# A change to a kernel

A Trainium2 kernel in raw Bass. Each change is traced through the code before it is run; then its result is given, and at the end why.

## The inputs

The reference program's inputs, by name, type and shape:

~~~text
x: float32 [16, 256, 512]
ctx_2048: float32 [16, 256, 512]
L0_xattn_ssm_kernel: float32 [32, 512]
L0_xattn_D: float32 [32]
L0_ffn_router_w: float32 [512, 8]
L0_ffn_Wa: float32 [8, 512, 128]
L0_ffn_Wb: float32 [8, 128, 512]
~~~

## The kernel

This version passes the check below. Parts that the changes do not touch are left out, as marked.

~~~python
from contextlib import ExitStack
import concourse.bass as bass
from concourse import mybir
F32 = mybir.dt.float32
I32 = mybir.dt.int32
ALU = mybir.AluOpType
ACT = mybir.ActivationFunctionType
AX_X = mybir.AxisListType.X
P = 128
B = 16
HD = 8
H = 32
L = 512
NB = L // P
E = 8
RANK = 128
EPS = 1e-5
HUGE = 3.0e38
PAD = P + L
CH = HD * B
TAIL = 3 * B
D0 = 3 * CH
D4 = D0 + CH
REC = D4 + CH // 2
CREC = CH + TAIL
UNITS = [(0, 2 * CH), (2 * CH, REC)]
NU = NB * len(UNITS)
STRIP = TAIL + CH
W0 = 3 * STRIP
W4 = W0 + CH
WX = W4 + CH
WREC = WX + CH
SUMS = 4
HALVES = [slice(0, NB // 2), slice(NB // 2, NB)]
STEPS = 14
CHOSEN = 5
TAB, YTAB = 13, 18
YB = 3
QUAD = 4
NQ = H // QUAD
WINDOWS = [8, 8, 12, 4]
NW = len(WINDOWS)
FIRST = [sum(WINDOWS[:i]) for i in range(NW)]
TILES = [2 * n + E - 1 for n in WINDOWS]
TFIRST = [sum(TILES[:i]) for i in range(NW)]
NT = sum(TILES)
WBASE = [sum(E * (n + 1) for n in WINDOWS[:i]) for i in range(NW)]
SPARE = sum(E * (n + 1) for n in WINDOWS)
ROWS = (SPARE + E - 1) * P
MAXT = max(TILES)
XR = 4
GR = 2
MORE = 8
TR = 3
K_ID, K_UP, K_ONE = 0, P, 2 * P
K_PREF = 3 * P
K_INIT = K_PREF + E
K_THR = K_INIT + NW * E
K_TRIL = K_THR + E * sum(WINDOWS)
K_JUMP = K_TRIL + E * E
K_BASE = K_JUMP + NW * E
K_SUM = K_BASE + NW * E
K_K = K_SUM + P
K_ROW = K_K + MAXT
NK = K_ROW + MAXT
def window_of_tile(t):
    return max(i for i in range(NW) if TFIRST[i] <= t)
def window_of_head(h):
    return max(i for i in range(NW) if FIRST[i] <= h)
def last_head(win):
    return FIRST[win] + WINDOWS[win] - 1
def opens(win):
    return last_head(win) + 4
def positions(s):
    return 8 if s >= H else 4 if opens(1) <= s < opens(2) else 6
def plan():
    table, t, turned, back, s = [], 0, None, [], 0
    while t < NT or turned is not None or back:
        slot = []
        for p in range(positions(s)):
            if p % 2 == 0:
                fresh = t if t < NT and opens(window_of_tile(t)) <= s else None
                t += fresh is not None
                slot.append(("A", fresh, turned))
                back.append(turned)
            else:
                out = back.pop(0) if len(back) > 1 or fresh is None else None
                slot.append(("B", out, fresh))
                turned = fresh
                if out is None and back and back[0] is None:
                    back.pop(0)
        table.append(slot)
        s += 1
        back = [b for b in back if b is not None]
    return table
PLAN = plan()
SLOTS = len(PLAN)
def done_slot(win):
    last = TFIRST[win] + TILES[win] - 1
    return next(s for s in range(SLOTS) if any(kind == "B" and a == last for kind, a, b in PLAN[s]))
def gathers():
    table, s, j = [], 0, 0
    while j < H:
        some = []
        while j < H and len(some) < (1 if s <= H else 4) and done_slot(window_of_head(j)) < s:
            some.append(j)
            j += 1
        table.append(some)
        s += 1
    return table
GATHER = gathers()
END = max(SLOTS, len(GATHER)) + 2
EARLY = sum(len(some) for some in GATHER[:H + 1])
def buffer_of(h):
    return h % GR if h < EARLY else GR + (h - EARLY) % MORE
def uses_of(h):
    return len([j for j in range(h + 1) if buffer_of(j) == buffer_of(h)])
def fetched(s):
    return GATHER[s] if 0 <= s < len(GATHER) else []
def steps_at(s):
    return PLAN[s] if s < SLOTS else []
MOMENTS = {0: [4, 5], 1: [6, 7]} | {s: [s + 6] for s in range(2, H - 6)}
BATCHES = {1: (4, 8)} | {4 * b - 3: (4 * b, 4 * b + 4) for b in range(2, NQ)}
def batch_count(h):
    return 1 if h == 0 else 2 if h < 4 else 2 + h // 4
def build(nc, x_t, x_turned, c_t, c_flat, taps, skip, w_r, w_a, w_b, consts, out_t):
    padded = nc.dram_tensor("padded_taps", [H, PAD], F32, kind="Internal").ap()
    sorted_x = nc.dram_tensor("sorted_rows", [ROWS, L], F32, kind="Internal").ap()
    outputs_of = [nc.dram_tensor(f"outputs{i}", [TILES[i] * P, L], F32, kind="Internal").ap() for i in range(NW)]
    with ExitStack() as ctx:
        def sb(name, shape, dt=F32):
            return ctx.enter_context(nc.sbuf_tensor(name, shape, dt))
        def sem(name):
            return ctx.enter_context(nc.semaphore(name))
        def bank(name):
            return ctx.enter_context(nc.psum_tensor(name, [P, 512], F32))
        cst = sb("cst", [P, NK])
        ident, before_me, ones, less_sum = (cst[:, k:k + P] for k in (K_ID, K_UP, K_ONE, K_SUM))
        preference = cst[:, K_PREF:K_PREF + E]
        minus_half = sb("minus_half", [P, 4])
        zeros = sb("zeros", [P, P])
        wa, wb = sb("wa", [P, E, NB, RANK]), sb("wb", [P, E, L])
        wa_flat, wb_flat = wa[:].rearrange("p e c n -> p (e c n)"), wb[:].rearrange("p e n -> p (e n)")
        wr, wr_c = sb("wr", [P, NB, E]), sb("wr_centred", [P, NB, E])
        skips = sb("skips", [H, 1])
        x = sb("x", [P, H, L])
        c_in = sb("c_in", [P, 2, NB, CREC])
        toep = sb("toep", [P, 2, L])
# ... lines 149 to 153 left out
        strips = wt[:, :, 0:W0].rearrange("p n (d c) -> p n d c", d=3)
        kp = wt[0:H].rearrange("p n c -> p (n c)")[:, 0:PAD]
        x2t = sb("x2_turned", [P, NB, CH])
        junk = qn
# ... lines 158 to 162 left out
        red = sb("red", [P, 4, QUAD])
        masks = sb("masks", [P, 2, max(WINDOWS), E])
        both = sb("both", [P, QUAD, E])
        at = sb("at", [P, 2, QUAD, E])
# ... lines 167 to 170 left out
        scaled, ex = sb("scaled", [P, 2, QUAD]), sb("ex", [P, 2, QUAD])
        full = sb("full", [P, E * max(E, max(WINDOWS))])
        of_e, ends_sb = sb("of_e", [P, 4, E]), sb("ends_sb", [P, E])
        upto = full[:, 0:E * E]
# ... lines 175 to 178 left out
        xgt = sb("xg_turned", [P, L])
        hid = sb("hidden", [P, RANK])
        hidt = sb("hidden_turned", [P, 2, P])
        yo = sb("yo", [P, TR, L])
        got = sb("got", [P, GR, 2 * L])
        spare = [a[:].rearrange("p i n c -> p (i n c)")[:, k * 2 * L:(k + 1) * 2 * L] for a in (pair, qs) for k in range(MORE // 2)]
        fetched_to = [(got[:, i] if i < GR else spare[i - GR]).rearrange("p (k n) -> p k n", k=2) for i in range(GR + MORE)]
        y_ps = [bank(f"y{i}") for i in range(YB)]
        t_ps, m_ps = bank("t_ps"), bank("m_ps")
        xg_ps, h_ps, o_ps = bank("xg_ps"), bank("h_ps"), bank("o_ps")
        s_const, s_taps, s_padd, s_padw = sem("const_loaded"), sem("taps_loaded"), sem("padded_step"), sem("padded_written")
        s_wr, s_wa, s_wb = sem("router_loaded"), sem("wa_loaded"), sem("wb_loaded")
        s_x = [sem(f"x_loaded{i}") for i in range(8)]
        s_c = [sem(f"c_loaded{i}") for i in range(2)]
        s_t = [sem(f"toep_loaded{i}") for i in range(2)]
        s_xt = sem("x_turned_loaded")
        s_set, s_zero = sem("constants_set"), sem("zero_rows_written")
        s_mean, s_wrc = sem("router_mean"), sem("router_centred")
        s_mo1, s_dev1, s_ve1, s_rstd1, s_sh1 = (sem(n) for n in ("mean_steps1", "deviations1", "var_eps1", "rstd1_ready", "shift1_ready"))
        s_cr, s_cT, s_d0, s_prod = sem("c_row_loaded"), sem("c_less_sum"), sem("own_products"), sem("products")
        s_qn, s_qT, s_qev, s_qs = sem("q_normed"), sem("q_turned"), sem("q_evacuated"), sem("q_sums")
        s_y, s_wt, s_tail, s_sum = sem("conv_done"), sem("weighted_units"), sem("tails_copied"), sem("sum_steps")
        s_att, s_lg = sem("x2_back"), sem("logits")
        s_x2, s_mo2, s_dev2, s_ve2 = sem("x2_kept"), sem("mean_steps2"), sem("deviations2"), sem("var_eps2")
        s_rs2, s_sh2, s_nn0, s_nn, s_rl = (sem(n) for n in ("rstd2_ready", "shift2_ready", "length_part", "squared_length", "rlength_ready"))
        s_xn = sem("xn_ready")
        s_rt, s_rank, s_end = sem("routing_steps"), sem("ranks"), sem("window_ends")
        s_slot, s_arg, s_ex, s_share = sem("slots_ready"), sem("exp_argument"), sem("exp_done"), sem("shares_ready")
        s_tab = sem("table_steps")
        s_sc = [sem(f"rows_sent{i}") for i in range(XR)]
        s_xg = [sem(f"rows_loaded{i}") for i in range(TR)]
        s_tt, s_xe = sem("rows_turned"), sem("rows_evacuated")
        s_h, s_he, s_ht, s_hte = sem("hidden_made"), sem("hidden_evacuated"), sem("hidden_turned_up"), sem("hidden_turned_out")
        s_o, s_oe = sem("outputs_made"), sem("outputs_evacuated")
        s_yo = [sem(f"outputs_stored{i}") for i in range(TR)]
        s_g = [sem(f"outputs_fetched{i}") for i in range(GR + MORE)]
        s_got, s_part, s_fin, s_out = sem("slot_parts"), sem("first_share_added"), sem("head_finished"), sem("stored")
        block = ctx.enter_context(nc.Block())
        def shifted(a, lo):
            return bass.AP(a.tensor, a.offset + lo, [a.ap[0], a.ap[1], [B, 3], [1, CH]])
        def spaced(a, lo, step):
            return bass.AP(a.tensor, a.offset + lo, [a.ap[0], a.ap[1], [step, 3], [1, CH]])
        def repeated(a):
            return a.unsqueeze(2).to_broadcast([P, NB, 3, CH])
        def loaded(engine, ap, top):
            return nc.values_load_multi_w_load_instructions(
                ap, engines=[engine], min_val=0, max_val=top,
                skip_runtime_bounds_check_because="the table is made on the chip from counts that its regions hold")[1]
        def chunk_of(kind, win, k, n):
            lo = E + kind * MAXT + k
            return table[0:1, win % 2, lo:lo + n]
        @block.sync
        def _(sp):
            rows, ends = {}, {}
            no_row = zeros[:].unsqueeze(1).to_broadcast([P, NB, P])
            def load_x(h):
                sp.dma_start(x[:, h, :], x_t[h]).then_inc(s_x[h % 8], 16)
            def load_c(h):
                if h >= 2:
                    sp.wait_ge(s_prod, h - 1)
                sp.dma_start(c_in[:, h % 2], c_t[h].rearrange("p (n c) -> p n c", n=NB)).then_inc(s_c[h % 2], 16)
            def load_c_row(h):
                if h >= 1:
                    sp.wait_ge(s_cT, h)
                sp.dma_start(c_row[:], c_flat[h]).then_inc(s_cr, 16)
            def load_toeplitz(h):
                if h >= 2:
                    sp.wait_ge(s_y, NU * (h - 1))
                sp.dma_start(toep[:, h % 2, :], bass.AP(padded.tensor, h * PAD + 1, [[1, P], [1, L]])).then_inc(s_t[h % 2], 16)
            def load_x_turned(h):
                if h >= 1:
                    sp.wait_ge(s_sum, 2 * SUMS * h)
                sp.dma_start(wt[:, :, WX:WREC], x_turned[h]).then_inc(s_xt, 16)
            def clear_rows(win, e):
                if e == 0:
                    sp.wait_ge(s_tab, YTAB * win + TAB)
                    ends[win] = loaded(mybir.EngineType.SP, table[0:1, win % 2, 0:E], ROWS - P)
                sp.dma_start(sorted_x[bass.ds(ends[win][e], P), :].rearrange("p (n c) -> p n c", n=NB), no_row).then_inc(s_zero, 16)
            def open_window(win):
                for i in range(XR):
                    uses = len([h for h in range(last_head(win) + 1) if h % XR == i])
                    sp.wait_ge(s_sc[i], 32 * uses)
                sp.wait_ge(s_zero, 16 * (E - 1 + E * (win + 1)))
            def load_rows(t):
                win = window_of_tile(t)
                k = t - TFIRST[win]
                if k % 8 == 0:
                    some = loaded(mybir.EngineType.SP, chunk_of(0, win, k, min(8, TILES[win] - k)), ROWS - P)
                    for i, v in enumerate(some):
                        rows[t + i] = v
                if t >= TR:
                    sp.wait_ge(s_tt, t - TR + 1)
                sp.dma_start(xg[:, t % TR, :], sorted_x[bass.ds(rows[t], P), :]).then_inc(s_xg[t % TR], 16)
            def store_rows(t):
                sp.wait_ge(s_oe, t + 1)
                k = t - TFIRST[window_of_tile(t)]
                sp.dma_start(outputs_of[window_of_tile(t)][k * P:(k + 1) * P, :], yo[:, t % TR, :]).then_inc(s_yo[t % TR], 16)
            def store(h):
                sp.wait_ge(s_fin, h + 1)
                sp.dma_start(out_t[h], x[:, h, :]).then_inc(s_out, 16)
            sp.dma_start(kp[:, P:PAD], taps).then_inc(s_taps, 16)
            sp.dma_start(skips[:], skip).then_inc(s_taps, 16)
            load_x(0)
            sp.dma_start(cst[:], consts).then_inc(s_const, 16)
            load_c_row(0)
            load_c(0)
            load_x(1)
            load_c(1)
            sp.wait_ge(s_padd, 1)
            sp.dma_start(padded, kp).then_inc(s_padw, 16)
            load_x(2)
            load_x(3)
            sp.dma_start(wr[:], w_r.rearrange("(c p) e -> p c e", p=P)).then_inc(s_wr, 16)
            sp.wait_ge(s_padw, 16)
            load_toeplitz(0)
            load_c_row(1)
            load_x_turned(0)
            for h in range(4, 8):
                load_x(h)
            def weights(s):
                n = s - 3
                if 0 <= n < NB:
                    sp.dma_start(wa[:, :, n, :], w_a[:, n * P:(n + 1) * P, :].rearrange("e p n -> p e n")).then_inc(s_wa, 16)
                    part = slice(2 * n, 2 * n + 2)
                    sp.dma_start(wb[:, part], w_b[part].rearrange("e p n -> p e n")).then_inc(s_wb, 16)
                if s == 2:
                    sp.wait_ge(s_set, 2)
                    for k in range(E - 1):
                        sp.dma_start(sorted_x[(SPARE + k) * P:(SPARE + k + 1) * P, :].rearrange("p (n c) -> p n c", n=NB), no_row).then_inc(s_zero, 16)
            ahead = 0
            for s in range(END):
                if s + 1 < H:
                    load_toeplitz(s + 1)
                if s + 2 < H:
                    load_c(s + 2)
                if s + 8 < H:
                    load_x(s + 8)
                weights(s)
                for p, (kind, a, b) in enumerate(steps_at(s)):
                    if p == 2 and s + 2 < H:
                        load_c_row(s + 2)
                    if p == 1 and 1 <= s < H:
                        load_x_turned(s)
                    for win in range(NW):
                        if s == opens(win) - 1 and p < E // 2:
                            clear_rows(win, 2 * p)
                            clear_rows(win, 2 * p + 1)
                    if kind == "A" and a is not None:
                        while ahead < min(NT, a + TR + 1) and opens(window_of_tile(ahead)) <= s:
                            load_rows(ahead)
                            ahead += 1
                    if kind == "B" and a is not None:
                        store_rows(a)
                for h in fetched(s - 2):
                    store(h)
                for win in range(NW):
                    if opens(win) == s + 1:
                        open_window(win)
                turned = len([a for slot in PLAN[:s + 1] for kind, a, b in slot if kind == "A" and a is not None])
                while ahead < min(NT, turned + TR) and opens(window_of_tile(ahead)) <= s + 1:
                    load_rows(ahead)
                    ahead += 1
            sp.wait_ge(s_out, 16 * H)
        @block.gpsimd
        def _(pool):
            def power(out, base, done):
                n = out.shape[-1]
                nc.gpsimd.tensor_tensor(out, base, minus_half[:, 0:n], ALU.pow).then_inc(done, 1)
            def scale1(lo, hi, no):
                pool.wait_ge(s_ve1, no)
                power(rstd1[:, lo:hi], ve1[:, lo:hi], s_rstd1)
                pool.wait_ge(s_rstd1, no)
                nc.gpsimd.tensor_tensor(shift1[:, lo:hi], nmean1[:, lo:hi], rstd1[:, lo:hi], ALU.mult).then_inc(s_sh1, 1)
            def scale2(d):
                lo, hi = 2 * d, 2 * d + 2
                pool.wait_ge(s_ve2, d + 1)
                power(rstd2[:, lo:hi], ve2[:, lo:hi], s_rs2)
                pool.wait_ge(s_rs2, d + 1)
                nc.gpsimd.tensor_tensor(shift2[:, lo:hi], nmean2[:, lo:hi], rstd2[:, lo:hi], ALU.mult).then_inc(s_sh2, 1)
            def lengths(d):
                lo, hi = 2 * d, 2 * d + 2
                pool.wait_ge(s_nn, d + 1)
                power(rlen[:, lo:hi], nn2[:, lo:hi], s_rl)
            def scatter(q):
                pool.wait_ge(s_slot, q + 1)
                for h in range(QUAD * q, QUAD * q + QUAD):
                    pool.wait_ge(s_xn, h + 1)
                    for k in range(2):
                        nc.gpsimd.indirect_dma_start(sorted_x, bass.IndirectOffsetOnAxis(slot_of[:, k, h:h + 1], 0),
                                                     xn[:, h % XR, :], None).then_inc(s_sc[h % XR], 16)
            def fetch(h):
                win = window_of_head(h)
# ... lines 371 to 376 left out
                if h == EARLY:
                    pool.wait_ge(s_wt, NU * H)
                if uses_of(h) > 1:
                    pool.wait_ge(s_fin, max(j for j in range(h) if buffer_of(j) == i) + 1)
                for k in range(2):
                    nc.gpsimd.indirect_dma_start(fetched_to[i][:, k, :], None, outputs_of[win],
                                                 bass.IndirectOffsetOnAxis(out_of[:, k, h:h + 1], 0)).then_inc(s_g[i], 16)
            nc.gpsimd.memset(minus_half[:], -0.5).then_inc(s_set, 1)
            nc.gpsimd.memset(zeros[:], 0.0).then_inc(s_set, 1)
# ... lines 386 to 401 left out
        def _(act):
            count = {"mo1": 0, "dev1": 0, "dev2": 0}
            def q_out(h):
                act.wait_ge(s_qT, h + 1)
                if h >= 2:
                    act.wait_ge(s_wt, NU * (h - 1))
                src = t_ps[:].rearrange("p (n c) -> p n c", n=NB)
                nc.scalar.copy(qs[:, h % 2, :, D0:D4], src).then_inc(s_qev, 1)
                nc.scalar.copy(qs[:, h % 2, :, D4:D4 + TAIL], src[:, :, 0:TAIL]).then_inc(s_qev, 1)
            def copy_tails(h, i):
                half = HALVES[i]
                act.wait_ge(s_wt, NU * h + NU // 2 * (i + 1))
                nc.scalar.copy(strips[:, half, :, 0:TAIL], strips[:, half, :, CH:STRIP]).then_inc(s_tail, 1)
                nc.scalar.copy(wt[:, half, W4 + CH // 2:WX], wt[:, half, W4:W4 + CH // 2]).then_inc(s_tail, 1)
            def moments1(h, turned):
                act.wait_ge(s_x[h % 8], 16 * (h // 8 + 1))
                if turned:
                    act.wait_ge(s_qT, turned)
                if count["dev2"]:
                    act.wait_ge(s_dev2, count["dev2"])
                if h:
                    act.wait_ge(s_dev1, h)
                nc.scalar.activation(junk[:], x[:, h, :], ACT.Copy, accum_out=total1[:, h:h + 1]).then_inc(s_mo1, 1)
                act.wait_ge(s_mo1, 2 * h + 1)
                nc.scalar.mul(nmean1[:, h:h + 1], total1[:, h:h + 1], -1.0 / L).then_inc(s_mo1, 1)
                act.wait_ge(s_mo1, 2 * h + 2)
                nc.scalar.activation(junk[:], x[:, h, :], ACT.Square, bias=nmean1[:, h:h + 1], accum_out=dev1[:, h:h + 1])\
                    .then_inc(s_dev1, 1)
                count["dev1"] = h + 1
            def norm_q(h):
                act.wait_ge(s_sh1, batch_count(h))
                if h:
                    act.wait_ge(s_qT, h)
                act.wait_ge(s_dev1, count["dev1"])
                if count["dev2"]:
                    act.wait_ge(s_dev2, count["dev2"])
                nc.scalar.activation(qn[:], x[:, h, :], ACT.Identity, bias=shift1[:, h:h + 1], scale=rstd1[:, h:h + 1]).then_inc(s_qn, 1)
            def keep_x2(h):
                act.wait_ge(s_att, h + 1)
                act.wait_ge(s_qn, h + 1)
                nc.scalar.activation(x[:, h, :], t_ps[:], ACT.Copy, accum_out=total2[:, h:h + 1]).then_inc(s_x2, 1)
                act.wait_ge(s_x2, h + 1)
                nc.scalar.mul(nmean2[:, h:h + 1], total2[:, h:h + 1], -1.0 / L).then_inc(s_mo2, 1)
            def square_x2(h):
                act.wait_ge(s_mo2, h + 1)
                act.wait_ge(s_qT, min(h + 3, H))
                act.wait_ge(s_dev1, count["dev1"])
                if h:
                    act.wait_ge(s_dev2, h)
                nc.scalar.activation(junk[:], x[:, h, :], ACT.Square, bias=nmean2[:, h:h + 1], accum_out=dev2[:, h:h + 1])\
                    .then_inc(s_dev2, 1)
                count["dev2"] = h + 1
            def norm_x(h):
                act.wait_ge(s_sh2, h // 2 + 1)
                if h >= XR:
                    act.wait_ge(s_sc[h % XR], 32 * (h // XR))
                nc.scalar.activation(xn[:, h % XR, :], x[:, h, :], ACT.Identity, bias=shift2[:, h:h + 1], scale=rstd2[:, h:h + 1])\
                    .then_inc(s_xn, 1)
            def exponentials(q):
                act.wait_ge(s_arg, 2 * (q + 1))
                nc.scalar.activation(ex[:, 0], scaled[:, 1], ACT.Exp).then_inc(s_ex, 1)
            def rows_out(t):
                act.wait_ge(s_tt, t + 1)
                if t:
                    act.wait_ge(s_h, t)
                nc.scalar.copy(xgt[:], xg_ps[:]).then_inc(s_xe, 1)
            def hidden_out(t):
                act.wait_ge(s_h, t + 1)
                if t:
                    act.wait_ge(s_ht, t)
                nc.scalar.copy(hid[:], h_ps[:, 0:RANK]).then_inc(s_he, 1)
            def hidden_turned_out(t):
                act.wait_ge(s_ht, t + 1)
                if t >= 2:
                    act.wait_ge(s_o, t - 1)
                nc.scalar.copy(hidt[:, t % 2, :], h_ps[:, RANK:RANK + P]).then_inc(s_hte, 1)
            def outputs_out(t):
                act.wait_ge(s_o, t + 1)
                if t >= TR:
                    act.wait_ge(s_yo[t % TR], 16 * (t // TR))
                nc.scalar.copy(yo[:, t % TR, :], o_ps[:]).then_inc(s_oe, 1)
            def evacuate(s, p):
                if p >= len(steps_at(s)):
                    return
                kind, a, b = PLAN[s][p]
                if kind == "A":
                    if a is not None:
                        rows_out(a)
                    if b is not None:
                        hidden_turned_out(b)
                else:
                    if a is not None:
                        outputs_out(a)
                    if b is not None:
                        hidden_out(b)
            moments1(0, 0)
            norm_q(0)
            for h in range(1, 4):
                moments1(h, 1)
            q_out(0)
            norm_q(1)
            for s in range(END):
                if 1 <= s <= H:
                    copy_tails(s - 1, 1)
                evacuate(s, 0)
                duo = (s - 3) // 2 if s % 2 and 0 <= (s - 3) // 2 < H // 2 else None
                if duo is not None:
                    norm_x(2 * duo)
                evacuate(s, 1)
                if duo is not None:
                    norm_x(2 * duo + 1)
                if s + 1 < H:
                    q_out(s + 1)
                evacuate(s, 2)
                if s < H:
# ... lines 517 to 521 left out
                for h in MOMENTS.get(s, []):
                    moments1(h, s + 2)
                if s % QUAD == 1 and 0 <= (s - 5) // QUAD < NQ:
                    exponentials((s - 5) // QUAD)
                evacuate(s, 4)
# ... lines 527 to 530 left out
                evacuate(s, 7)
        @block.tensor
        def _(pe):
            offsets = {}
            def turn_c(h):
                pe.wait_ge(s_cr, 16 * (h + 1))
                if h >= 3:
                    pe.wait_ge(s_x2, h - 2)
                elif h:
                    pe.wait_ge(s_qev, 2 * h)
                for n in range(NB):
                    turned = pe.matmul(t_ps[:, n * P:(n + 1) * P], c_row[:, n * P:(n + 1) * P], less_sum, start=(n == 0),
                                       stop=(n == NB - 1), skip_group_check=True)
                turned.then_inc(s_cT, 1)
            def turn_q(h):
                pe.wait_ge(s_qn, h + 1)
                pe.wait_ge(s_d0, h + 1)
                for n in range(NB):
                    turned = pe.matmul(t_ps[:, n * P:(n + 1) * P], qn[:, n * P:(n + 1) * P], ident, start=(n == 0),
                                       stop=(n == NB - 1), is_transpose=True, skip_group_check=True)
                turned.then_inc(s_qT, 1)
            def convolve(h, u):
                r, f = divmod(u, 2)
                if u == 0:
                    pe.wait_ge(s_t[h % 2], 16 * (h // 2 + 1))
                    pe.wait_ge(s_prod, h + 1)
                no = NU * h + u
                if no >= YB:
                    pe.wait_ge(s_wt, no - YB + 1)
                lo, hi = UNITS[f]
                for n in range(r + 1):
                    product = pe.matmul(y_ps[no % YB][:, 0:hi - lo], toep[:, h % 2, (r - n) * P:(r - n + 1) * P],
                                        pair[:, h % 2, n, lo:hi], start=(n == 0), stop=(n == r))
                product.then_inc(s_y, 1)
            def turn_x2(h):
                pe.wait_ge(s_sum, 2 * SUMS * (h + 1))
                if h + 2 < H:
                    pe.wait_ge(s_qev, 2 * (h + 3))
                else:
                    pe.wait_ge(s_x2, h)
                for n in range(NB):
                    turned = pe.matmul(t_ps[:, n * P:(n + 1) * P], x2t[:, n, :], ident, start=(n == 0),
                                       stop=(n == NB - 1), is_transpose=True, skip_group_check=True)
                turned.then_inc(s_att, 1)
            def logits(h):
                i, q = h % QUAD, h // QUAD
                if h == 0:
                    pe.wait_ge(s_wrc, 1)
                if i == 0 and q:
                    pe.wait_ge(s_slot, q)
                    if window_of_head(h) != window_of_head(h - 1):
                        pe.wait_ge(s_tab, YTAB * (window_of_head(h) - 1) + 1)
                for n in range(NB):
                    product = pe.matmul(m_ps[:, i * E:(i + 1) * E], x2t[:, n, :], wr_c[:, n, :], start=(n == 0), stop=(n == NB - 1),
                                        skip_group_check=True)
                product.then_inc(s_lg, 1)
            def ranks(q):
                win = window_of_head(QUAD * q)
                fresh = QUAD * q == FIRST[win]
                pe.wait_ge(s_rt, STEPS * (q + 1))
                so_far = cst[:, K_INIT + win * E:K_INIT + (win + 1) * E] if fresh else counts[:, q % 2]
                pe.matmul(m_ps[:, 32:64], before_me, both[:].rearrange("p i e -> p (i e)"), start=True, stop=False, skip_group_check=True)
                pe.matmul(m_ps[:, 32:64], ones, so_far.unsqueeze(1).to_broadcast([P, QUAD, E]), start=False, stop=False, skip_group_check=True)
                for i in range(QUAD - 1):
                    product = pe.matmul(m_ps[:, 32 + (i + 1) * E:64], ones, both[:, i].unsqueeze(1).to_broadcast([P, QUAD - 1 - i, E]),
                                        start=False, stop=(i == QUAD - 2), skip_group_check=True)
                product.then_inc(s_rank, 1)
                if QUAD * q + QUAD - 1 == last_head(win):
                    pe.matmul(m_ps[:, 64:64 + E], ones, counts[:, (q + 1) % 2], start=True, stop=True, skip_group_check=True).then_inc(s_end, 1)
            def turn_rows(t):
                pe.wait_ge(s_xg[t % TR], 16 * (t // TR + 1))
                if t:
                    pe.wait_ge(s_xe, t)
                for n in range(NB):
                    turned = pe.matmul(xg_ps[:, n * P:(n + 1) * P], xg[:, t % TR, n * P:(n + 1) * P], ident, start=(n == 0),
                                       stop=(n == NB - 1), is_transpose=True, skip_group_check=True)
                turned.then_inc(s_tt, 1)
            def weights_of(t):
                win = window_of_tile(t)
                if t == TFIRST[win]:
                    pe.wait_ge(s_tab, YTAB * win + TAB)
                offsets[t], = loaded(mybir.EngineType.PE, chunk_of(1, win, t - TFIRST[win], 1), (E - 1) * L)
            def hidden(t):
                if t == 0:
                    pe.wait_ge(s_wa, 16 * NB)
                pe.wait_ge(s_xe, t + 1)
                if t:
                    pe.wait_ge(s_hte, t)
                for n in range(NB):
                    product = pe.matmul(h_ps[:, 0:RANK], xgt[:, n * P:(n + 1) * P], wa_flat[:, bass.ds(offsets[t] + n * RANK, RANK)],
                                        start=(n == 0), stop=(n == NB - 1))
                product.then_inc(s_h, 1)
            def turn_hidden(t):
                pe.wait_ge(s_he, t + 1)
                pe.matmul(h_ps[:, RANK:RANK + P], hid[:], ident, start=True, stop=True, is_transpose=True,
                          skip_group_check=True).then_inc(s_ht, 1)
            def outputs(t):
                if t == 0:
                    pe.wait_ge(s_wb, 16 * E // 2)
                pe.wait_ge(s_hte, t + 1)
                if t:
                    pe.wait_ge(s_oe, t)
                pe.matmul(o_ps[:], hidt[:, t % 2, :], wb_flat[:, bass.ds(offsets[t], L)], start=True, stop=True).then_inc(s_o, 1)
            def experts(s, p):
                if p >= len(steps_at(s)):
                    return
                kind, a, b = PLAN[s][p]
                if kind == "A":
                    if a is not None:
                        turn_rows(a)
                    if b is not None:
                        turn_hidden(b)
                else:
                    if a is not None:
                        outputs(a)
                    if b is not None:
                        weights_of(b)
                        hidden(b)
            pe.wait_ge(s_const, 16)
            turn_c(0)
            turn_q(0)
            pe.wait_ge(s_wr, 16)
            for n in range(NB):
                mean = pe.matmul(m_ps[:, 0:E], ones, wr[:, n, :], start=(n == 0), stop=(n == NB - 1), skip_group_check=True)
            mean.then_inc(s_mean, 1)
            for s in range(END):
                this, following, back = s < H, s + 1 < H, 1 <= s <= H
                if this:
                    convolve(s, 0)
                experts(s, 0)
                if this:
                    convolve(s, 1)
                if following:
                    turn_c(s + 1)
                experts(s, 1)
                if s % QUAD == 1 and 0 <= (s - 5) // QUAD < NQ:
                    ranks((s - 5) // QUAD)
                if this:
                    convolve(s, 2)
                    convolve(s, 3)
                if following:
                    turn_q(s + 1)
                experts(s, 2)
                if this:
                    convolve(s, 4)
                if back:
                    turn_x2(s - 1)
                    logits(s - 1)
                experts(s, 3)
                if this:
                    convolve(s, 5)
                experts(s, 4)
                if this:
                    convolve(s, 6)
                experts(s, 5)
                if this:
                    convolve(s, 7)
                experts(s, 6)
                experts(s, 7)
        @block.vector
        def _(dve):
            def var_eps(lo, hi, dev, ve, done):
                nc.vector.tensor_scalar(ve[:, lo:hi], dev[:, lo:hi], 1.0 / L, EPS, ALU.mult, ALU.add).then_inc(done, 1)
            def own_products(h):
                dve.wait_ge(s_c[h % 2], 16 * (h // 2 + 1))
                dve.wait_ge(s_cT, h + 1)
                if h >= 2:
                    dve.wait_ge(s_y, NU * (h - 1))
                nc.vector.tensor_tensor(pair[:, h % 2, :, D0:D4], t_ps[:].rearrange("p (n c) -> p n c", n=NB), c_in[:, h % 2, :, 0:CH], ALU.mult)\
                    .then_inc(s_d0, 1)
            def products(h):
                c, p = c_in[:, h % 2], pair[:, h % 2]
                own = c[:, :, 0:CH]
                nc.vector.tensor_tensor(p[:, :, 0:D0].rearrange("p n (d c) -> p n d c", d=3), repeated(own), shifted(own, B), ALU.mult)
                nc.vector.tensor_tensor(p[:, :, D4:REC], c[:, :, 0:CH // 2], c[:, :, CH // 2:CH], ALU.mult).then_inc(s_prod, 1)
            def q_sums(h):
                dve.wait_ge(s_qev, 2 * h + 2)
                q = qs[:, h % 2]
                own = q[:, :, D0:D4]
                nc.vector.tensor_tensor(q[:, :, 0:D0].rearrange("p n (d c) -> p n d c", d=3), repeated(own), shifted(own, B), ALU.add)\
                    .then_inc(s_qs, 1)
                dve.wait_ge(s_qs, 2 * h + 1)
                nc.vector.tensor_tensor(q[:, :, D4:REC], own[:, :, 0:CH // 2], own[:, :, CH // 2:CH], ALU.add).then_inc(s_qs, 1)
            def weigh(h, u):
                r, f = divmod(u, 2)
                no = NU * h + u
                dve.wait_ge(s_y, no + 1)
                if u == 0:
                    dve.wait_ge(s_qs, 2 * (h + 1))
                    if h == 0:
                        dve.wait_ge(s_padw, 16)
                if h and u % (NU // 2) == 0:
                    dve.wait_ge(s_sum, SUMS * (2 * h - 1 + 2 * u // NU))
                q, y = qs[:, h % 2, r], y_ps[no % YB]
                if f == 0:
                    nc.vector.tensor_tensor(strips[:, r, 0:2, TAIL:STRIP], y[:, 0:2 * CH].rearrange("p (d c) -> p d c", d=2),
                                            q[:, 0:2 * CH].rearrange("p (d c) -> p d c", d=2), ALU.mult).then_inc(s_wt, 1)
                else:
                    nc.vector.tensor_tensor(wt[:, r, 2 * STRIP + TAIL:W4 + CH // 2], y[:, 0:REC - 2 * CH], q[:, 2 * CH:REC], ALU.mult)\
                        .then_inc(s_wt, 1)
            def sum_pairs(h, i):
                first = SUMS * (2 * h + i)
                w = wt[:, HALVES[i]]
                own, rolled = spaced(w, TAIL, STRIP), spaced(w, TAIL - B, STRIP - B)
                rest = w[:, :, W0:WREC].rearrange("p n (d c) -> p n d c", d=3)
                dve.wait_ge(s_wt, NU * h + NU // 2 * (i + 1))
                dve.wait_ge(s_tail, 2 * (2 * h + i + 1))
                nc.vector.tensor_tensor(rolled, own, rolled, ALU.add).then_inc(s_sum, 1)
# ... lines 739 to 747 left out
            def lengths(d):
                lo, hi = 2 * d, 2 * d + 2
                dve.wait_ge(s_rs2, d + 1)
                nc.vector.tensor_tensor(nn[:, lo:hi], rstd2[:, lo:hi], rstd2[:, lo:hi], ALU.mult).then_inc(s_nn0, 1)
                dve.wait_ge(s_nn0, 2 * d + 1)
                nc.vector.tensor_tensor(nn2[:, lo:hi], nn[:, lo:hi], dev2[:, lo:hi], ALU.mult).then_inc(s_nn0, 1)
                dve.wait_ge(s_nn0, 2 * d + 2)
                nc.vector.tensor_scalar(nn2[:, lo:hi], nn2[:, lo:hi], 1e-24, None, ALU.max).then_inc(s_nn, 1)
            def wide(a):
                return a.unsqueeze(2).to_broadcast([P, QUAD, E])
            lower = preference.unsqueeze(1).to_broadcast([P, QUAD, E])
            def masks_of(q):
                i0 = QUAD * q - FIRST[window_of_head(QUAD * q)]
                return [masks[:, k, i0:i0 + QUAD, :] for k in range(2)]
# ... lines 762 to 766 left out
                def step(ins):
                    done[0] += 1
                    ins.then_inc(s_rt, 1)
                    dve.wait_ge(s_rt, first + done[0])
# ... lines 771 to 787 left out
                def step(ins):
                    done[0] += 1
                    ins.then_inc(s_rt, 1)
                    dve.wait_ge(s_rt, first + done[0])
# ... lines 792 to 801 left out
            def slots(q):
                hs = slice(QUAD * q, QUAD * q + QUAD)
                win = window_of_head(QUAD * q)
                i0 = QUAD * q - FIRST[win]
                dve.wait_ge(s_rank, q + 1)
                if QUAD * q + QUAD - 1 == last_head(win):
                    dve.wait_ge(s_end, win + 1)
                pos = m_ps[:, 32:64].rearrange("p (i e) -> p i e", e=E).unsqueeze(1).to_broadcast([P, 2, QUAD, E])
                nc.vector.tensor_tensor(at[:], masks[:, :, i0:i0 + QUAD, :], pos, ALU.mult).then_inc(s_got, 1)
                dve.wait_ge(s_got, q + 1)
                with nc.allow_low_precision(reason="row numbers are whole and below 2 ** 16"):
                    nc.vector.tensor_reduce(slot_of[:, :, hs], at[:], AX_X, ALU.add).then_inc(s_slot, 1)
            def arguments(q):
                hs = slice(QUAD * q, QUAD * q + QUAD)
                dve.wait_ge(s_rl, 2 * (q + 1))
                if q:
                    dve.wait_ge(s_ex, q)
                nc.vector.tensor_tensor(scaled[:, 0], rstd2[:, hs], rlen[:, hs], ALU.mult).then_inc(s_arg, 1)
                dve.wait_ge(s_arg, 2 * q + 1)
                nc.vector.tensor_tensor(scaled[:, 1], scaled[:, 0], red[:, 2], ALU.mult).then_inc(s_arg, 1)
            def shares(q):
                hs = slice(QUAD * q, QUAD * q + QUAD)
                dve.wait_ge(s_ex, q + 1)
                nc.vector.tensor_scalar(ex[:, 1], ex[:, 0], 1.0, None, ALU.add).then_inc(s_share, 1)
                dve.wait_ge(s_share, 3 * q + 1)
                nc.vector.reciprocal(share[:, 0, hs], ex[:, 1]).then_inc(s_share, 1)
                dve.wait_ge(s_share, 3 * q + 2)
                nc.vector.tensor_tensor(share[:, 1, hs], ex[:, 0], share[:, 0, hs], ALU.mult).then_inc(s_share, 1)
            def keep_ends(win):
                dve.wait_ge(s_end, win + 1)
                nc.vector.tensor_copy(ends_sb[:], m_ps[:, 64:64 + E]).then_inc(s_tab, 1)
                dve.wait_ge(s_tab, YTAB * win + 1)
# ... lines 834 to 838 left out
                def step(ins):
                    done[0] += 1
                    ins.then_inc(s_tab, 1)
                    dve.wait_ge(s_tab, first + done[0])
# ... lines 843 to 863 left out
            def find_outputs(win):
                n = WINDOWS[win]
                first = YTAB * win + TAB
                done = [0]
                count, upto_e, moved = of_e[:, 0], of_e[:, 1], of_e[:, 3]
                chosen = passed[:, 0:2 * n * E].rearrange("p (k i e) -> p k i e", k=2, e=E)
                def step(ins):
                    done[0] += 1
                    ins.then_inc(s_tab, 1)
                    dve.wait_ge(s_tab, first + done[0])
                hs = slice(FIRST[win], FIRST[win] + n)
                back = of_k[:].rearrange("p a b -> p (a b)")[:, 0:2 * n].rearrange("p (k i) -> p k i", k=2)
                step(nc.vector.tensor_tensor(moved, upto_e, count, ALU.subtract))
                step(nc.vector.scalar_tensor_tensor(moved, moved, float(P), cst[:, K_BASE + win * E:K_BASE + (win + 1) * E], ALU.mult, ALU.subtract))
                step(nc.vector.tensor_tensor(chosen, masks[:, :, 0:n, :], moved.unsqueeze(1).unsqueeze(1).to_broadcast([P, 2, n, E]), ALU.mult))
                step(nc.vector.tensor_reduce(back, chosen, AX_X, ALU.add))
                step(nc.vector.tensor_tensor(out_of[:, :, hs], back, slot_of[:, :, hs], ALU.add))
            def combine(h):
                q = h // QUAD
                dve.wait_ge(s_share, 3 * (q + 1))
                i = buffer_of(h)
                dve.wait_ge(s_g[i], 32 * uses_of(h))
                for k in range(2):
                    added = nc.vector.scalar_tensor_tensor(x[:, h, :], fetched_to[i][:, k, :], share[:, k, h:h + 1], x[:, h, :], ALU.mult, ALU.add)
                    if k == 0:
                        added.then_inc(s_part, 1)
                        dve.wait_ge(s_part, h + 1)
                added.then_inc(s_fin, 1)
            nc.vector.memset(kp[:, 0:P], 0.0)
            dve.wait_ge(s_taps, 32)
            nc.vector.tensor_tensor(kp[:, P:P + 1], kp[:, P:P + 1], skips[:], ALU.add).then_inc(s_padd, 1)
            dve.wait_ge(s_dev1, 1)
            var_eps(0, 1, dev1, ve1, s_ve1)
            own_products(0)
            products(0)
            q_sums(0)
            dve.wait_ge(s_dev1, 4)
            var_eps(1, 4, dev1, ve1, s_ve1)
            dve.wait_ge(s_mean, 1)
            nc.vector.scalar_tensor_tensor(wr_c[:], m_ps[:, 0:E].unsqueeze(1).to_broadcast([P, NB, E]), -1.0 / L, wr[:], ALU.mult, ALU.add)\
                .then_inc(s_wrc, 1)
            for s in range(END):
                this, following, quad = s < H, s + 1 < H, (s - 5) // QUAD
                routed = s % QUAD == 1 and 0 <= quad < NQ
                if this:
                    weigh(s, 0)
                    weigh(s, 1)
                if 1 <= s <= H:
                    sum_pairs(s - 1, 1)
                if following:
                    own_products(s + 1)
                if s % 2 and 0 <= (s - 3) // 2 < H // 2:
                    lengths((s - 3) // 2)
                if this:
                    weigh(s, 2)
                    weigh(s, 3)
                ended = window_of_head(QUAD * quad) if routed and QUAD * quad + QUAD - 1 == last_head(window_of_head(QUAD * quad)) else None
                choosing = s % QUAD == 0 and 0 <= (s - 4) // QUAD < NQ
                if routed:
                    slots(quad)
                if ended is not None:
                    keep_ends(ended)
                if following:
                    products(s + 1)
                    q_sums(s + 1)
                if this:
                    weigh(s, 4)
                    sum_pairs(s, 0)
# ... lines 932 to 963 left out
def kernel(x, ctx_2048, L0_xattn_ssm_kernel, L0_xattn_D, L0_ffn_router_w, L0_ffn_Wa, L0_ffn_Wb):
# ... lines 965 to 972 left out
    consts = np.zeros((P, NK), np.float32)
# ... lines 974 to 978 left out
    consts[:, K_SUM:K_SUM + P] = 2.0 * np.eye(P) - np.tile(np.eye(B), (HD, HD))
# ... lines 980 to 995 left out
    for name, a in ins.items():
        a = np.ascontiguousarray(a)
        arrays[f"in_{name}_dram"] = a
        args.append(nc.dram_tensor(f"in_{name}_dram", a.shape, mybir.dt.from_np(a.dtype), kind="ExternalInput").ap())
    args.append(nc.dram_tensor("out_dram", [H, P, L], F32, kind="ExternalOutput").ap())
# ... lines 1001 to 1005 left out
~~~

## The check

Each version is built for the chip and then run in the instruction-level simulator with its race detector on. The run must end, and the outputs must be finite and agree with the reference within bounds. A version can fail by a data race, a semaphore race, a deadlock, NaN or inf, wrong values, a read of memory that it has not written, or a refusal by the build. The simulator fills memory that was never written with NaN and refuses most reads of bytes that still belong to an earlier tile.

## Change 1, to the kernel above

~~~diff
--- before.py
+++ after.py
@@ -38,7 +38,7 @@
 YB = 3
 QUAD = 4
 NQ = H // QUAD
-WINDOWS = [8, 8, 12, 4]
+WINDOWS = [16, 12, 4]
 NW = len(WINDOWS)
 FIRST = [sum(WINDOWS[:i]) for i in range(NW)]
 TILES = [2 * n + E - 1 for n in WINDOWS]
@@ -52,15 +52,14 @@
 GR = 2
 MORE = 8
 TR = 3
-K_ID, K_UP, K_ONE = 0, P, 2 * P
-K_PREF = 3 * P
+K_ID, K_SUM, K_UP, K_ONE = 0, P, 2 * P, 3 * P
+K_PREF = 4 * P
 K_INIT = K_PREF + E
 K_THR = K_INIT + NW * E
 K_TRIL = K_THR + E * sum(WINDOWS)
 K_JUMP = K_TRIL + E * E
 K_BASE = K_JUMP + NW * E
-K_SUM = K_BASE + NW * E
-K_K = K_SUM + P
+K_K = K_BASE + NW * E
 K_ROW = K_K + MAXT
 NK = K_ROW + MAXT
 def window_of_tile(t):
@@ -72,7 +71,7 @@
 def opens(win):
     return last_head(win) + 4
 def positions(s):
-    return 8 if s >= H else 4 if opens(1) <= s < opens(2) else 6
+    return 8 if s >= H else 6
 def plan():
     table, t, turned, back, s = [], 0, None, [], 0
     while t < NT or turned is not None or back:
@@ -95,6 +94,7 @@
     return table
 PLAN = plan()
 SLOTS = len(PLAN)
+LATE = min(a for slot in PLAN[H:] for kind, a, b in slot if kind == "A" and a is not None)
 def done_slot(win):
     last = TFIRST[win] + TILES[win] - 1
     return next(s for s in range(SLOTS) if any(kind == "B" and a == last for kind, a, b in PLAN[s]))
@@ -109,7 +109,7 @@
         s += 1
     return table
 GATHER = gathers()
-END = max(SLOTS, len(GATHER)) + 2
+END = max(SLOTS, len(GATHER)) + 3
 EARLY = sum(len(some) for some in GATHER[:H + 1])
 def buffer_of(h):
     return h % GR if h < EARLY else GR + (h - EARLY) % MORE
@@ -186,7 +186,7 @@
         y_ps = [bank(f"y{i}") for i in range(YB)]
         t_ps, m_ps = bank("t_ps"), bank("m_ps")
         xg_ps, h_ps, o_ps = bank("xg_ps"), bank("h_ps"), bank("o_ps")
-        s_const, s_taps, s_padd, s_padw = sem("const_loaded"), sem("taps_loaded"), sem("padded_step"), sem("padded_written")
+        s_first, s_const, s_taps, s_padd, s_padw = sem("first_consts"), sem("const_loaded"), sem("taps_loaded"), sem("padded_step"), sem("padded_written")
         s_wr, s_wa, s_wb = sem("router_loaded"), sem("wa_loaded"), sem("wb_loaded")
         s_x = [sem(f"x_loaded{i}") for i in range(8)]
         s_c = [sem(f"c_loaded{i}") for i in range(2)]
@@ -220,6 +220,8 @@
             return bass.AP(a.tensor, a.offset + lo, [a.ap[0], a.ap[1], [step, 3], [1, CH]])
         def repeated(a):
             return a.unsqueeze(2).to_broadcast([P, NB, 3, CH])
+        def turned_hidden(t):
+            return h_ps[:, RANK:RANK + P] if t < LATE else y_ps[0][:, 0:P]
         def loaded(engine, ap, top):
             return nc.values_load_multi_w_load_instructions(
                 ap, engines=[engine], min_val=0, max_val=top,
@@ -276,22 +278,18 @@
             def store(h):
                 sp.wait_ge(s_fin, h + 1)
                 sp.dma_start(out_t[h], x[:, h, :]).then_inc(s_out, 16)
-            sp.dma_start(kp[:, P:PAD], taps).then_inc(s_taps, 16)
-            sp.dma_start(skips[:], skip).then_inc(s_taps, 16)
             load_x(0)
-            sp.dma_start(cst[:], consts).then_inc(s_const, 16)
+            sp.dma_start(cst[:, 0:K_UP], consts[:, 0:K_UP]).then_inc(s_first, 16)
             load_c_row(0)
             load_c(0)
             load_x(1)
             load_c(1)
-            sp.wait_ge(s_padd, 1)
-            sp.dma_start(padded, kp).then_inc(s_padw, 16)
+            load_c_row(1)
+            sp.dma_start(wr[:], w_r.rearrange("(c p) e -> p c e", p=P)).then_inc(s_wr, 16)
+            sp.dma_start(cst[:, K_UP:NK], consts[:, K_UP:NK]).then_inc(s_const, 16)
             load_x(2)
             load_x(3)
-            sp.dma_start(wr[:], w_r.rearrange("(c p) e -> p c e", p=P)).then_inc(s_wr, 16)
             sp.wait_ge(s_padw, 16)
-            load_toeplitz(0)
-            load_c_row(1)
             load_x_turned(0)
             for h in range(4, 8):
                 load_x(h)
@@ -329,7 +327,7 @@
                             ahead += 1
                     if kind == "B" and a is not None:
                         store_rows(a)
-                for h in fetched(s - 2):
+                for h in fetched(s - 3):
                     store(h)
                 for win in range(NW):
                     if opens(win) == s + 1:
@@ -474,7 +472,7 @@
                 act.wait_ge(s_ht, t + 1)
                 if t >= 2:
                     act.wait_ge(s_o, t - 1)
-                nc.scalar.copy(hidt[:, t % 2, :], h_ps[:, RANK:RANK + P]).then_inc(s_hte, 1)
+                nc.scalar.copy(hidt[:, t % 2, :], turned_hidden(t)).then_inc(s_hte, 1)
             def outputs_out(t):
                 act.wait_ge(s_o, t + 1)
                 if t >= TR:
@@ -487,18 +485,30 @@
                 if kind == "A":
                     if a is not None:
                         rows_out(a)
-                    if b is not None:
+                    if b is not None and b < LATE:
                         hidden_turned_out(b)
                 else:
+                    up = PLAN[s][p - 1][2]
+                    late = up is not None and up >= LATE
+                    if late and up == a:
+                        hidden_turned_out(up)
                     if a is not None:
                         outputs_out(a)
+                    if late and up != a:
+                        hidden_turned_out(up)
                     if b is not None:
                         hidden_out(b)
+            act.dma_start(kp[:, P:PAD], taps).then_inc(s_taps, 16)
+            act.dma_start(skips[:], skip).then_inc(s_taps, 16)
+            act.wait_ge(s_padd, 1)
+            act.dma_start(padded, kp).then_inc(s_padw, 16)
             moments1(0, 0)
+            act.wait_ge(s_padw, 16)
+            act.dma_start(toep[:, 0, :], bass.AP(padded.tensor, 1, [[1, P], [1, L]])).then_inc(s_t[0], 16)
             norm_q(0)
+            q_out(0)
             for h in range(1, 4):
                 moments1(h, 1)
-            q_out(0)
             norm_q(1)
             for s in range(END):
                 if 1 <= s <= H:
@@ -614,7 +624,7 @@
                 if t == 0:
                     pe.wait_ge(s_wa, 16 * NB)
                 pe.wait_ge(s_xe, t + 1)
-                if t:
+                if t and t <= LATE:
                     pe.wait_ge(s_hte, t)
                 for n in range(NB):
                     product = pe.matmul(h_ps[:, 0:RANK], xgt[:, n * P:(n + 1) * P], wa_flat[:, bass.ds(offsets[t] + n * RANK, RANK)],
@@ -622,7 +632,11 @@
                 product.then_inc(s_h, 1)
             def turn_hidden(t):
                 pe.wait_ge(s_he, t + 1)
-                pe.matmul(h_ps[:, RANK:RANK + P], hid[:], ident, start=True, stop=True, is_transpose=True,
+                if t == LATE:
+                    pe.wait_ge(s_wt, NU * H)
+                elif t > LATE:
+                    pe.wait_ge(s_hte, t)
+                pe.matmul(turned_hidden(t), hid[:], ident, start=True, stop=True, is_transpose=True,
                           skip_group_check=True).then_inc(s_ht, 1)
             def outputs(t):
                 if t == 0:
@@ -638,27 +652,36 @@
                 if kind == "A":
                     if a is not None:
                         turn_rows(a)
-                    if b is not None:
+                    if b is not None and b < LATE:
                         turn_hidden(b)
                 else:
+                    up = PLAN[s][p - 1][2]
+                    late = up is not None and up >= LATE
+                    if late and up == a:
+                        turn_hidden(up)
                     if a is not None:
                         outputs(a)
+                    if late and up != a:
+                        turn_hidden(up)
                     if b is not None:
                         weights_of(b)
                         hidden(b)
-            pe.wait_ge(s_const, 16)
+            pe.wait_ge(s_first, 16)
             turn_c(0)
             turn_q(0)
+            convolve(0, 0)
+            convolve(0, 1)
             pe.wait_ge(s_wr, 16)
+            pe.wait_ge(s_const, 16)
             for n in range(NB):
                 mean = pe.matmul(m_ps[:, 0:E], ones, wr[:, n, :], start=(n == 0), stop=(n == NB - 1), skip_group_check=True)
             mean.then_inc(s_mean, 1)
             for s in range(END):
                 this, following, back = s < H, s + 1 < H, 1 <= s <= H
-                if this:
+                if 0 < s < H:
                     convolve(s, 0)
                 experts(s, 0)
-                if this:
+                if 0 < s < H:
                     convolve(s, 1)
                 if following:
                     turn_c(s + 1)
@@ -894,8 +917,8 @@
             nc.vector.tensor_tensor(kp[:, P:P + 1], kp[:, P:P + 1], skips[:], ALU.add).then_inc(s_padd, 1)
             dve.wait_ge(s_dev1, 1)
             var_eps(0, 1, dev1, ve1, s_ve1)
+            products(0)
             own_products(0)
-            products(0)
             q_sums(0)
             dve.wait_ge(s_dev1, 4)
             var_eps(1, 4, dev1, ve1, s_ve1)
~~~

### Trace

1. Hunks in the diff's order.
- `WINDOWS` becomes [16, 12, 4]. NW, FIRST, TILES, NT, MAXT, ROWS, the table offsets and the `outputs_of` sizes follow.
- `K_SUM` moves to column 128. UP, ONE and PREF shift by 128 columns.
- `positions` loses its 4. `LATE` is new, END is +3, and `store` uses `fetched(s - 3)`.
- `s_first` is a new semaphore. `turned_hidden(t)` selects `h_ps` or `y_ps[0]`.
- SP start: `cst` loads in two parts, `load_c_row(1)` and `wr` come earlier, and taps, skips, `padded` and toeplitz 0 leave.
- ACT start: it receives those DMAs. `q_out(0)` moves ahead of moments 1 to 3, and late hidden-turn evacuations move to B positions.
- PE: late turns go to B positions, `hidden` has a narrower wait, and `convolve(0, 0)` and `(0, 1)` move before the loop.
- DVE start: `products(0)` now precedes `own_products(0)`.

2. Windows. FIRST is 0, 16, 28; TILES is 39, 31, 15; NT is 85; `opens` gives 19, 31, 35. SPARE is 8*(17+13+5) = 280, and ROWS is 287*128 = 36736, still below 2**16. `masks` grows by 256 bytes a partition, and other growth is small. Clears run at slots 18, 30 and 34, each with at least 6 positions, so `p < E // 2` covers all 8 experts. The table makers are left out, so their use of the sizes is not judged.

3. LATE. Slots 19 to 31 take 3 fresh tiles each: 13*3 = 39 tiles, 0 to 38. Slot 32 starts at tile 39, so LATE = 39, the first tile of window 1, which opened at 31. The list behind `min` is not empty.

4. Constants. Does anything read the second part of `cst` before it lands? `turn_c` uses `less_sum` (columns 128:256) and `turn_q` uses `ident` (0:128), both in the part that `pe.wait_ge(s_first, 16)` covers. `ones` is first read by the mean matmuls, after `pe.wait_ge(s_const, 16)`. DVE waits `s_mean` 1 before routing, which carries `s_const` to it. This closes.

5. Taps on the ACT queue. ACT issues taps and skips, then waits `s_padd` 1. DVE does its memset, waits `s_taps` 32, adds, and increments `s_padd`. No cycle. `padded` is then written, and `act.wait_ge(s_padw, 16)` precedes the toeplitz read. SP also waits `s_padw` before `load_x_turned(0)` overwrites `wt`, and `weigh(0, 0)` waits it too. `s_t[0]` reaches 16 from ACT. The next increment, for h=2, waits `s_y` 8, which follows `convolve(0, 0)`'s wait for 16.

6. Can the new PE and ACT starting order deadlock? `turn_q(0)` waits `s_qn` 1 and `s_d0` 1. ACT reaches `norm_q(0)` after moments1(0) and toeplitz issue, needing `s_sh1` from the Pool, fed by `s_ve1` after `s_dev1` 1. `q_out(0)` then needs `s_qT` 1, and DVE's `q_sums(0)` needs `s_qev` 2 before it waits `s_dev1` 4; ACT now gives `s_qev` before moments 1 to 3. SP's `load_c_row(1)` waits `s_cT` 1, which `turn_c(0)` supplies from loads issued earlier. No cycle.

7. The DVE swap, first half: can `convolve(0, 1)` read `pair[..., D0:D4]` before `own_products(0)` writes it? `s_prod` 1 now comes before that write. PE, however, passed `turn_q(0)`'s `pe.wait_ge(s_d0, h + 1)` earlier in its program, and `s_d0` is incremented by the own product itself. For later h the loop still runs `own_products` first. This half holds.

8. The DVE swap, second half: what orders `products(0)` after the load of `c_in[:, 0]`? The load is `sp.dma_start(c_in[:, h % 2], ...).then_inc(s_c[h % 2], 16)`. The only printed DVE wait on it is in `own_products`: `dve.wait_ge(s_c[h % 2], 16 * (h // 2 + 1))`. The body of `products` is printed in full and contains no wait; it starts with the multiply of `repeated(own)` by `shifted(own, B)`, both in `c_in[:, 0]`. In the old order DVE passed the `s_c` wait first; now it comes after both reads.

9. Could an earlier DVE wait imply it? Before `products(0)` DVE waits `s_taps` 32 and `s_dev1` 1. `s_taps` covers taps and skips only. `s_dev1` 1 comes from `moments1(0, 0)`, which waited `s_x[0]` 16 and, earlier on ACT, `s_padd` 1. None involves `s_c[0]`, or `s_cT`, or any PE result. `var_eps(0, 1, ...)` adds no wait.

10. Does queue order help? `load_x(0)` is issued before `load_c(0)` on SP, so x landing says nothing about a later DMA. The Trainium skill's DMA page says nothing orders DMAs across the 16 engines, and the completion semaphore at its full count is the ordering available. The DMA write of `c_in[:, 0]` and the DVE read are therefore unordered, whatever the timing. If the load has landed by then, the values are right and the pair is still a race. If it has not, the read is of unwritten bytes.

11. Remaining places: the late turn into `y_ps[0]`. Turn 39 waits `s_wt` NU*H = 256, so every weigh has finished with the y banks. Turn t > 39 waits `s_hte` t, so ACT's read of the previous turn is over. For `hidden(t)` with t > 39, `h_ps` must be free of `hidden_out(t-1)`. In B, `turn_hidden(t-1)` precedes `hidden(t)` on PE and waits `s_he` t. That closes the bank.

12. Late order on ACT and PE agrees: both do the turn before outputs only if `up == a`, else after. When `up != a`, `outputs(a)` needs the `s_hte` of an earlier tile, already evacuated. `hidden_out(b)` waits `s_ht` b, supplied by the turn just before. No cycle shows.

13. Stores: with `fetched(s - 3)` the last gather slot len-1 is stored at s = len+2, inside END = max + 3, so `s_out` reaches 16*H.

14. Weighing: one fault stands, met near the start on every schedule: `products(0)` reads `c_in` with no wait for its load. The race detector should report that pair of accesses. A read of unwritten bytes is only the variant where the load is slow, so it ranks second. The forecast is a data race on `c_in[:, 0]`.

Verdict before the run: it fails with a data race (chance of passing: 4 in 100).

### Result

The version failed with a data race.

~~~text
RaceCondition: Single-core race (core 0)
READ(c_in) without proper synchronization with prior op WRITE(c_in) that updates c_loaded0 to 16, but this READ only waited on c_loaded0 >= 0. The prior op is SDMA packets on HWDGE queue of SP (qSPDynamicHW) engines 0,1,2,3,4,5,6,7,8,9,10,11,12,13,14,15 (#3 on engine 0).
Prior Instruction I-55 :  SP DMACopy out=[dt.float32@c_in_set:[[1408, 128], [1, 704]]] in=[dt.float32@in_c_t_dram_set:[[704, 128], [1, 704]]] queue=qSPDynamicHW mode=Copy oob_is_err=True cce_op=AluOpType.bypass single_packet=False ant_dge_precooked=True  update:S[c_loaded0]+=16
Current Instruction I-9745 : DVE TensorTensor out=[dt.float32@pair_set:[[4608, 128], [576, 4], [1, 384]]] in=[dt.float32@c_in_set:[[1408, 128], [176, 4], [0, 3], [1, 128]], dt.float32@c_in_set+16:[[1408, 128], [176, 4], [16, 3], [1, 128]]] op=AluOpType.mult 
~~~

## Trying a fix

Step 8 found this: I-9745 is `products(0)` reading `c_in` with `c_loaded0` awaited only to 0; I-55, `load_c(0)`, raises it to 16. The swap also lets `load_c(2)`, waiting only `s_prod` 1, overwrite `c_in[:, 0]` before `own_products(0)` reads it; `s_d0` must guard that.

~~~diff
--- before.py
+++ after.py
@@ -239,4 +239,5 @@
                 if h >= 2:
                     sp.wait_ge(s_prod, h - 1)
+                    sp.wait_ge(s_d0, h - 1)
                 sp.dma_start(c_in[:, h % 2], c_t[h].rearrange("p (n c) -> p n c", n=NB)).then_inc(s_c[h % 2], 16)
             def load_c_row(h):
@@ -918,4 +919,5 @@
             dve.wait_ge(s_dev1, 1)
             var_eps(0, 1, dev1, ve1, s_ve1)
+            dve.wait_ge(s_c[0], 16)
             products(0)
             own_products(0)
~~~

The new DVE wait counts all 16 of `c_loaded0` before either read in `products(0)`. The `s_d0` wait holds `load_c(2)` until `own_products(0)` has read its half; for later heads `s_prod` already follows `s_d0`. No cycle arises: `s_d0` 1 needs only `s_cT` 1 and `s_c[0]` 16, both fed by loads issued earlier. The remaining risk lies in the late turns, the larger windows and the left-out lines, which the first fault may have hidden. Chance of passing: 83 in 100.

The patched version passed the check.

The run confirms that both waits together pass; it was not run on a chip. The first wait cures the reported race and the swap stays. The `s_d0` wait closes a second hole that no run reported or tested alone, so that hunk rests on the code. It gives up starting `load_c(2)` before the own product; for later heads it adds nothing. The try says that `s_d0` 1 needs only two waits; DVE's program also puts `s_taps` 32 and `s_dev1` 1 before it, but neither of these needs `load_c(2)`, so there is still no cycle. Restoring the old call order would also mend both, at the cost of the swap.

## Why change 1 failed

The deciding rule is in the message and the Trainium skill's DMA page: data has landed only once the full completion increment has arrived. Before the change, program order put `own_products(0)`, with its wait on `s_c[0]`, ahead of `products(0)`.

The second hole has its own rule: a load may overwrite a buffer only after every compute reader has finished, so the waits that free `c_in[:, 0]` here must together cover both of its readers. In the old order `s_prod` 1 followed both readers; after the swap it follows only one.

A chip would be harmed too: a slow load lets DVE multiply unloaded bytes.

The trace in hindsight. Steps 8 to 10 decided it, and the message confirms that pair.

Step 14 is false in "one fault stands": the code shows two. Step 7 noted that `s_prod` 1 now precedes the own product, but followed only `pair`. It did not ask what `load_c(2)`, released by `s_prod` 1, may overwrite. The patched version waits on `s_d0` there.

The recounted numbers hold: 85 tiles, LATE 39, SPARE 280, ROWS 36736, `s_wt` 256. The patched version leaves the late turns into `y_ps[0]` as they are and passes, which agrees with steps 11 and 12.

To carry over. When two calls on one engine swap places, list the waits that the call now first inherited from the other, and also each consumer elsewhere that took that call's semaphore as proof that both calls had finished.
